# Final residual add moved from the Vector engine to an accumulating GpSimd DMA into the output, with the store, buffer-reuse and gate waits reworked around it

A Trainium2 kernel in raw Bass, reviewed for correctness before it was run.

## The reference

~~~python
import numpy as np
import jax
import jax.numpy as jnp
def _softmax(x, axis=-1):
    return jax.nn.softmax(x, axis=axis)
def _gelu(x):
    return jax.nn.gelu(x, approximate=True)
def _silu(x):
    return jax.nn.silu(x)
def _sigmoid(x):
    return jax.nn.sigmoid(x)
def _layernorm(x, axis=-1, eps=1e-05):
    m = jnp.mean(x, axis=axis, keepdims=True)
    v = jnp.var(x, axis=axis, keepdims=True)
    return (x - m) / jnp.sqrt(v + eps)
def _scatter_add(tgt, idx, src, axis=0):
    return tgt.at[idx].add(src)
def _segment_sum(src, seg, n):
    return jax.ops.segment_sum(src, seg, n)
kernel_name = 'mk_adaln_d1_jaxref_r2_c5599c'
def setup_inputs(seed: int=0):
    np.random.seed(seed)
    _w = jnp.asarray
    def _L0_attn_setup():
        import jax, jax.numpy as jnp
        import numpy as np
        DT = 0.01
        OMEGA_MAX = 100.0
        key = jax.random.key(seed)
        ks = jax.random.split(key, 7)
        B, T, D, M = (4, 2048, 512, 64)
        N = 2 * M
        u = jax.random.normal(ks[0], (B, T, D), dtype=jnp.float32)
        W_omega = jax.random.normal(ks[1], (M, D), dtype=jnp.float32) * 0.02
        b_omega = jnp.ones((M,), dtype=jnp.float32)
        W_zeta = jax.random.normal(ks[2], (M, D), dtype=jnp.float32) * 0.02
        b_zeta = jnp.zeros((M,), dtype=jnp.float32)
        W_B = jax.random.normal(ks[3], (N, D), dtype=jnp.float32) * (0.1 / np.sqrt(D))
        b_B = jnp.zeros((N,), dtype=jnp.float32)
        C = jax.random.normal(ks[4], (D, N), dtype=jnp.float32) * 0.01
        D_mat = jax.random.normal(ks[5], (D, D), dtype=jnp.float32) * 0.01
        return dict(u=u, W_omega=W_omega, b_omega=b_omega, W_zeta=W_zeta, b_zeta=b_zeta, W_B=W_B, b_B=b_B, C=C, D_mat=D_mat)
    _L0_attn_in = _L0_attn_setup()
    def _L0_ffn_setup():
        import jax, jax.numpy as jnp
        import numpy as np
        DIM = 512
        def _reference_tuple_inner(x, W_r, W_k, W_v, mu_r, mu_k):
            B, T, C = x.shape
            x_prev = jnp.concatenate([jnp.zeros((B, 1, C), x.dtype), x[:, :-1, :]], axis=1)
            xr = mu_r * x + (1.0 - mu_r) * x_prev
            xk = mu_k * x + (1.0 - mu_k) * x_prev
            r = jax.nn.sigmoid(jnp.einsum('btc,dc->btd', xr, W_r))
            k = jnp.einsum('btc,dc->btd', xk, W_k)
            k_act = jnp.square(jax.nn.relu(k))
            out = r * jnp.einsum('btc,dc->btd', k_act, W_v)
            new_state = x[:, -1, :]
            return (out, new_state)
        key = jax.random.key(seed)
        ks = jax.random.split(key, 6)
        B, T, C = (8, 1024, DIM)
        x = jax.random.normal(ks[0], (B, T, C), dtype=jnp.float32)
        s = 1.0 / np.sqrt(C)
        W_r = jax.random.uniform(ks[1], (C, C), jnp.float32, -s, s)
        W_k = jax.random.uniform(ks[2], (C, C), jnp.float32, -s, s)
        W_v = jax.random.uniform(ks[3], (C, C), jnp.float32, -s, s)
        mu_r = jax.random.uniform(ks[4], (C,), jnp.float32)
        mu_k = jax.random.uniform(ks[5], (C,), jnp.float32)
        return {'x': x, 'W_r': W_r, 'W_k': W_k, 'W_v': W_v, 'mu_r': mu_r, 'mu_k': mu_k}
    _L0_ffn_in = _L0_ffn_setup()
    _L0_c = _w((lambda *s: np.random.randn(*s).astype(np.float32) * 0.05)(4, 512))
    _L0_wmod = _w((lambda *s: np.random.randn(*s).astype(np.float32) * 0.05)(512, 6 * 512) * 512 ** (-0.5))
    _d = {'L0_attn_u': _L0_attn_in['u'], 'L0_attn_W_omega': _L0_attn_in['W_omega'], 'L0_attn_b_omega': _L0_attn_in['b_omega'], 'L0_attn_W_zeta': _L0_attn_in['W_zeta'], 'L0_attn_b_zeta': _L0_attn_in['b_zeta'], 'L0_attn_W_B': _L0_attn_in['W_B'], 'L0_attn_b_B': _L0_attn_in['b_B'], 'L0_attn_C': _L0_attn_in['C'], 'L0_attn_D_mat': _L0_attn_in['D_mat'], 'L0_ffn_W_r': _L0_ffn_in['W_r'], 'L0_ffn_W_k': _L0_ffn_in['W_k'], 'L0_ffn_W_v': _L0_ffn_in['W_v'], 'L0_ffn_mu_r': _L0_ffn_in['mu_r'], 'L0_ffn_mu_k': _L0_ffn_in['mu_k'], 'L0_c': _L0_c, 'L0_wmod': _L0_wmod}
    _x0 = _d['L0_attn_u']
    _d['L0_attn_u'] = jax.random.normal(jax.random.fold_in(jax.random.key(seed), 1), (4, 2048, 512), dtype=_x0.dtype)
    del _x0
    return _d
def reference(L0_attn_u, L0_attn_W_omega, L0_attn_b_omega, L0_attn_W_zeta, L0_attn_b_zeta, L0_attn_W_B, L0_attn_b_B, L0_attn_C, L0_attn_D_mat, L0_ffn_W_r, L0_ffn_W_k, L0_ffn_W_v, L0_ffn_mu_r, L0_ffn_mu_k, L0_c, L0_wmod):
    def _L0_attn_ref(u, W_omega, b_omega, W_zeta, b_zeta, W_B, b_B, C, D_mat):
        import jax, jax.numpy as jnp
        import numpy as np
        DT = 0.01
        OMEGA_MAX = 100.0
        B, T, D = u.shape
        M = W_omega.shape[0]
        omega = jax.nn.softplus(jnp.einsum('btd,md->btm', u, W_omega) + b_omega)
        omega = jnp.clip(omega, 0.0001, OMEGA_MAX)
        zeta = jax.nn.sigmoid(jnp.einsum('btd,md->btm', u, W_zeta) + b_zeta)
        A = omega * omega
        S = 1.0 / (1.0 + DT * DT * A)
        d = 1.0 - zeta
        F = jnp.einsum('btd,nd->btn', u, W_B) + b_B
        def step(x, inp):
            A_t, S_t, d_t, F_t = inp
            z = x[:, :M]
            y = x[:, M:]
            z_new = d_t * (S_t * z - DT * A_t * S_t * y)
            y_new = d_t * (DT * S_t * z + S_t * y)
            x_new = jnp.concatenate([z_new, y_new], axis=-1) + F_t
            return (x_new, x_new)
        x0 = jnp.zeros((B, 2 * M), dtype=u.dtype)
        tm = lambda a: jnp.swapaxes(a, 0, 1)
        _, xs = jax.lax.scan(step, x0, (tm(A), tm(S), tm(d), tm(F)))
        xs = jnp.swapaxes(xs, 0, 1)
        y = jnp.einsum('btn,dn->btd', xs, C) + jnp.einsum('bte,de->btd', u, D_mat)
        return y
    def _L0_ffn_ref(x, W_r, W_k, W_v, mu_r, mu_k):
        import jax, jax.numpy as jnp
        import numpy as np
        DIM = 512
        def _reference_tuple_inner(x, W_r, W_k, W_v, mu_r, mu_k):
            B, T, C = x.shape
            x_prev = jnp.concatenate([jnp.zeros((B, 1, C), x.dtype), x[:, :-1, :]], axis=1)
            xr = mu_r * x + (1.0 - mu_r) * x_prev
            xk = mu_k * x + (1.0 - mu_k) * x_prev
            r = jax.nn.sigmoid(jnp.einsum('btc,dc->btd', xr, W_r))
            k = jnp.einsum('btc,dc->btd', xk, W_k)
            k_act = jnp.square(jax.nn.relu(k))
            out = r * jnp.einsum('btc,dc->btd', k_act, W_v)
            new_state = x[:, -1, :]
            return (out, new_state)
        return _reference_tuple_inner(x, W_r, W_k, W_v, mu_r, mu_k)[0]
    x = L0_attn_u
    mod = (_silu(L0_c) @ L0_wmod).reshape(L0_c.shape[0], 6, 1, -1)
    sa, ca, ga, sb, cb, gb = (mod[:, 0], mod[:, 1], mod[:, 2], mod[:, 3], mod[:, 4], mod[:, 5])
    ga = (2 * (ga >= 0) - 1) * jnp.maximum(jnp.abs(ga), 0.25)
    gb = (2 * (gb >= 0) - 1) * jnp.maximum(jnp.abs(gb), 0.25)
    h = _layernorm(x, axis=-1) * (1 + ca) + sa
    x = x + ga * _L0_attn_ref(h, L0_attn_W_omega, L0_attn_b_omega, L0_attn_W_zeta, L0_attn_b_zeta, L0_attn_W_B, L0_attn_b_B, L0_attn_C, L0_attn_D_mat)
    h = _layernorm(x, axis=-1) * (1 + cb) + sb
    x = x + gb * _L0_ffn_ref(h, L0_ffn_W_r, L0_ffn_W_k, L0_ffn_W_v, L0_ffn_mu_r, L0_ffn_mu_k)
    return x
_drawn_inputs = setup_inputs
def setup_inputs(seed=0):
    import zlib
    import numpy as np
    out = dict(_drawn_inputs(seed))
    spreads = {'L0_attn_b_omega': (1.0, 0.6), 'L0_attn_b_zeta': (0.0, 0.8), 'L0_attn_b_B': (0.0, 0.8)}
    factors = {'L0_attn_W_omega': 8.0,
     'L0_attn_W_zeta': 8.0,
     'L0_attn_W_B': 8.0,
     'L0_attn_C': 8.0,
     'L0_ffn_W_r': 8.0,
     'L0_ffn_W_k': 3.042,
     'L0_ffn_W_v': 2.768,
     'L0_ffn_mu_r': 8.0,
     'L0_ffn_mu_k': 5.032}
    for name, (base, spread) in spreads.items():
        noise = np.random.default_rng([zlib.crc32(name.encode()), seed]).standard_normal(out[name].shape)
        drawn = base * np.exp(spread * noise) if base else spread * noise
        out[name] = jnp.asarray(drawn.astype(out[name].dtype))
    for name, factor in factors.items():
        out[name] = (out[name] * factor).astype(out[name].dtype)
    return out
~~~

## The kernel before

This version passed the check below.

Parts that the change does not touch are left out, as marked.

~~~python
from contextlib import ExitStack
import numpy as np
import concourse.bass as bass
from concourse import mybir
F32 = mybir.dt.float32
F32R = mybir.dt.float32r
ALU = mybir.AluOpType
ACT = mybir.ActivationFunctionType
B, T, D, M = 4, 2048, 512, 64
P = 128
KC = D // P
CHUNK, UNIT, HALF = 512, 256, 256
CPB = T // CHUNK
UPB = T // UNIT
NCHUNK, NUNIT = B * CPB, B * UPB
TPU, TPC = UNIT // P, CHUNK // P
TOP = 4
DT, OMEGA_MIN, OMEGA_MAX, EPS, GATE_MIN = 0.01, 1e-4, 100.0, 1e-5, 0.25
EXP_CAP = 1e30
A_K, A_R, B_K, B_R, FIRST_K, FIRST_R, SHIFT, NTAB = 0, 4, 8, 12, 16, 20, 24, 28
STEP_ZETA, STEP_OMEGA, STEP_RECIPROCAL = 1, 3, 5
STEP_PREFIX = STEP_RECIPROCAL + 11 + 4 * (TOP - 1) + 5 * ((HALF >> TOP).bit_length() - 1)
STEP_ROOTS = STEP_PREFIX + 6
STEPS = STEP_ROOTS + 2 * (TOP - 1) + 5
EDGES = 2 + 3 * (UPB - 1)
WARM = (20, 8)
def build(nc, d):
    ctx = ExitStack()
    with ctx:
        def sb(name, shape, dt=F32):
            return ctx.enter_context(nc.sbuf_tensor(name, shape, dt))
        def sem(name):
            return ctx.enter_context(nc.semaphore(name))
# ... lines 34 to 68 left out
        h = [[sb(f"h_{n}{i}", [P, KC, CHUNK], F32R) for n in ("hi", "lo")] for i in range(2)]
        x2 = sb("x2", [P, 4, TPU, D])
        sum2 = sb("sum2", [P, 2, TPU])
        neg_mean2 = sb("neg_mean2", [P, 2, TPU])
# ... lines 73 to 78 left out
        with nc.sbuf_tensor("stage_mix", [P, 2, KC, D], F32) as stage_mix:
            pass
        mixs = [[sb(f"mix_{n}_{w}", [P, KC, UNIT], F32R) for w in ("hi", "lo")] for n in "kr"]
        with nc.sbuf_tensor("stage_kk", [P, KC, D], F32) as stage_kk:
            pass
        kks = [sb(f"kk_{m}", [P, KC, UNIT], F32R) for m in ("hi", "lo")]
        with nc.sbuf_tensor("stage_out", [P, KC, D], F32) as stage_out:
            pass
        xn2 = sb("xn2", [P, TPU, D])
        rt = sb("rt", [P, TPU, D])
        kk = sb("kk", [P, 2, 2 * UNIT])
        om_pos = sb("om_pos", [P, HALF])
# ... lines 91 to 101 left out
        xss = [sb(f"xs_{m}", [P, CHUNK], F32R) for m in ("hi", "lo")]
        x2_a, x2_b = (x2[:, i:i + 2].rearrange("p a t n -> p (a t) n") for i in (0, 2))
        mix_place = mix_full[:, :].rearrange("p a k t -> p (a k t)").rearrange("p (k n) -> p k n", k=KC)
        STAGE = {"sa": x2_a, "ca": x2_b, "proj": kk[:, :, :].rearrange("p a (c t) -> p (a c) t", c=2),
                 "wd": stage_out, "wc": xs, "ga": x2_a, "gb": mix_place, "cb": stage_mix[:, 1], "sb": mix_place,
                 "wk": stage_mix[:, 0], "wr": x2_b, "wv": stage_kk}
        def banks(name):
            return ctx.enter_context(nc.psum_tensor(name, [P, 2, 512], F32))
# ... lines 110 to 142 left out
        s_h = sem("s_h")
        s_h_hi, s_h_lo = sem("s_h_hi"), sem("s_h_lo")
        s_p = sem("s_p")
        s_pev = sem("s_pev")
        s_wexp = sem("s_wexp")
        s_softln = sem("s_softln")
        s_hh = sem("s_hh")
        s_y_bias = sem("s_y_bias")
        s_rec = sem("s_rec")
        s_xs = sem("s_xs")
        s_xs_hi, s_xs_lo = sem("s_xs_hi"), sem("s_xs_lo")
        s_x2in = [sem(f"s_x2in{r}") for r in range(4)]
        s_cd = sem("s_cd")
        s_gated = sem("s_gated")
        s_x2 = sem("s_x2")
        s_mean2, s_sq2, s_var2 = sem("s_mean2"), sem("s_sq2"), sem("s_var2")
        s_rstd2 = sem("s_rstd2")
        s_xn2 = sem("s_xn2")
        s_t2 = sem("s_t2")
        s_prev = sem("s_prev")
        s_edge = sem("s_edge")
        s_mix = sem("s_mix")
        s_mix_hi = [sem("s_mix_k_hi"), sem("s_mix_r_hi")]
        s_mix_lo = [sem("s_mix_k_lo"), sem("s_mix_r_lo")]
        s_k, s_r, s_v = sem("s_k"), sem("s_r"), sem("s_v")
        s_relu, s_kk = sem("s_relu"), sem("s_kk")
        s_kk_hi, s_kk_lo = sem("s_kk_hi"), sem("s_kk_lo")
        s_rt = sem("s_rt")
        s_rv = sem("s_rv")
        s_rvg = sem("s_rvg")
        s_out = sem("s_out")
        s_stored = sem("s_stored")
        x_rows = d["x"].rearrange("(q i p) n -> q p i n", p=P, i=TPC)
        x_units = d["x"].rearrange("(u i p) n -> u p i n", p=P, i=TPU)
        out_units = d["out"].rearrange("(u i p) n -> u p i n", p=P, i=TPU)
        rows = d["gate_rows"]
        rows_spread = rows.rearrange("g b (q n) -> g (b q) n", n=B * D // P)
        def mod_piece(v):
            return d["wmod"][:, v * D:(v + 1) * D].rearrange("(k p) n -> p k n", p=P)
        def weight_piece(name):
            return d[name].rearrange("(k p) n -> p k n", p=P)
        f0_rows = f0[0:B, :, :, :].rearrange("p q i t -> p q (i t)")
        ROW = {"sa": f0_rows[:, 0, :], "ca": f0_rows[:, 1, :], "cb": f0_rows[:, 1, :], "sb": rt[0:B, 0, :]}
        MOD_PART = {"sa": 0, "ca": 1, "ga": 2, "sb": 3, "cb": 4, "gb": 5}
        WEIGHTS = {"proj": proj, "wd": wd, "wc": wc, "wk": wk, "wr": wr, "wv": wv}
        def h_done(q, k):
            return q * KC + k + 1 - (2 if q else 0)
        block = ctx.enter_context(nc.Block())
        @block.sync
        def _(sp):
            def x0_half(i):
                sp.dma_start(x_in[:, 2 * i:2 * i + 2, :], x_rows[0][:, 2 * i:2 * i + 2, :]).then_inc(s_x0[i], 16)
            def mod_in(what):
                sp.dma_start(STAGE[what][:, :, :], mod_piece(MOD_PART[what])).then_inc(s_in[what], 16)
            def weight_in(what):
                sp.dma_start(STAGE[what][:, :, :], weight_piece(what)).then_inc(s_in[what], 16)
            sp.dma_start(c_in[:, :, :], d["c"]).then_inc(s_c, 16)
            x0_half(0)
            mod_in("sa")
            x0_half(1)
            for small, name in ((ident[:, :], "ident"), (scan_bias[:, :], "scan_bias"), (mu[:, :, :], "mu")):
# ... lines 204 to 221 left out
            for g in range(2):
                sp.dma_start(rows[g], kk[0:B, g, :]).then_inc(s_rows, 16)
            sp.wait_ge(s_mod["ga"], 1)
            for u in range(2):
                sp.dma_start(x2[:, u], x_units[u]).then_inc(s_x2in[u], 16)
            sp.wait_ge(s_rows, 32)
            for g in range(2):
                sp.dma_start(gate_cols[:, 0, g, :], rows_spread[g]).then_inc(s_gate_in, 16)
            weight_in("wv")
            sp.wait_ge(s_gate, 1)
            for g in range(2):
                sp.dma_start(rows_spread[g], gate_cols[:, 0, g, :]).then_inc(s_rows, 16)
            sp.wait_ge(s_rows, 64)
            sp.dma_start(gate_a[:, :], rows[0, 0:1, :].partition_broadcast(P)).then_inc(s_gate_a, 16)
            sp.dma_start(gate_b[:, :], rows[1, 0:1, :].partition_broadcast(P)).then_inc(s_gate_b, 16)
            sp.wait_ge(s_t1, 2 * KC)
            sp.dma_start(x_in[:, :, :], x_rows[2]).then_inc(s_xin, 16)
            sp.wait_ge(s_weight_hi["wr"], 1)
            sp.wait_ge(s_weight_lo["wr"], 1)
            sp.dma_start(x2[:, 2], x_units[2]).then_inc(s_x2in[2], 16)
            sp.wait_ge(s_t1, 3 * KC)
            sp.dma_start(x_in[:, :, :], x_rows[3]).then_inc(s_xin, 16)
            sp.sem_inc(s_stored, 16)
            for u in range(NUNIT):
                b, s = u // UPB, u % UPB
                if s == 6 and b + 1 < B:
                    sp.wait_ge(s_gated, (b + 1) * (UPB * TPU))
                    sp.dma_start(gate_a[:, :], rows[0, b + 1:b + 2, :].partition_broadcast(P)).then_inc(s_gate_a, 16)
                if u + 3 < NUNIT:
                    sp.wait_ge(s_stored, u * 16 + 16)
                    sp.dma_start(x2[:, (u + 3) % 4], x_units[u + 3]).then_inc(s_x2in[(u + 3) % 4], 16)
                if s % 2 == 1 and u // 2 + 4 < NCHUNK:
                    q = u // 2 + 4
                    sp.wait_ge(s_t1, q * KC)
                    sp.dma_start(x_in[:, :, :], x_rows[q]).then_inc(s_xin, 16)
                sp.wait_ge(s_out, u * TPU + 2 * TPU)
                sp.dma_start(out_units[u], x2[:, u % 4]).then_inc(s_stored, 16)
                if s + 1 == UPB and b + 1 < B:
                    sp.dma_start(gate_b[:, :], rows[1, b + 1:b + 2, :].partition_broadcast(P)).then_inc(s_gate_b, 16)
            sp.wait_ge(s_stored, 16 * (NUNIT + 1))
        @block.tensor
        def _(pe):
            def product(out, act, weight, acc0=True, acc1=True, last=None, passes=((0, 0), (0, 1), (1, 0))):
                n = len(act[0])
                mm = None
                for a, w in passes:
                    if (a, w) == passes[2] and last is not None:
                        pe.wait_ge(*last)
                    for k in range(n):
                        mm = pe.matmul(out, act[a][k], weight[w][k],
                                       start=acc0 and a == 0 and w == 0 and k == 0,
                                       stop=acc1 and (a, w) == passes[2] and k == n - 1)
                return mm
            def t1_blocks(q, ks):
                for k in ks:
                    for i in range(TPC):
                        mm = pe.transpose(ps_pt[:, k % 2, i * P:(i + 1) * P],
                                          x_in[:, i, k * P:(k + 1) * P], ident[:, :])
                    mm.then_inc(s_t1, 1)
            def projections(q):
                h_q = h[q % 2]
                pe.wait_ge(s_h_hi, q * KC + KC)
                pe.wait_ge(s_h_lo, q * KC + KC)
                for m in range(2):
                    product(ps_pt[:, m, :],
                            [[proj[w][:, k, m * P:(m + 1) * P] for k in range(KC)] for w in range(2)],
                            [[h_q[w][:, k, :] for k in range(KC)] for w in range(2)]).then_inc(s_p, 1)
            def h_part(u, banks, tiles=range(TPU)):
                h_q, at = h[(u // 2) % 2], (u % 2) * UNIT
# ... lines 291 to 299 left out
            def t2_blocks(u):
                pe.wait_ge(s_xn2, u * TPU + TPU)
                for k in range(KC):
                    for i in range(TPU):
# ... lines 304 to 403 left out
            def v_product(u):
                pe.wait_ge(s_kk_hi, u * 2 + 2)
                pe.wait_ge(s_kk_lo, u * 2 + 2)
                if u == 0:
                    pe.wait_ge(s_weight_lo["wv"], 1)
                if u + 1 < NUNIT and u != 1:
                    pe.wait_ge(s_mix, u * 2 * KC + 4 * KC)
                else:
                    pe.wait_ge(s_rv, u * TPU + TPU)
                for i in range(TPU):
                    product(ps_tv[:, i, :],
# ... lines 415 to 426 left out
            def transposed_mixes_in(u):
                pe.wait_ge(s_rv, u * TPU)
                t2_blocks(u)
            pe.wait_ge(s_gated, 2 * TPU)
# ... lines 431 to 445 left out
            h_part(3, ps_cd)
            pe.wait_ge(s_rv, 3 * TPU)
            t2_blocks(2)
            states_part(3, ps_cd)
            rest_transposed_in(3)
            for u in range(2, NUNIT):
                q = u // 2
                k_product(u)
                if u + 1 < NUNIT:
                    transposed_mixes_in(u + 1)
                if u % 2 == 0:
                    if q + 2 < NCHUNK:
                        projections(q + 2)
                    r_product(u)
                    if u + 2 < NUNIT:
                        cd_product(u + 2)
                else:
                    if u + 2 < NUNIT:
                        cd_product(u + 2)
                    if q + 3 < NCHUNK:
# ... lines 466 to 471 left out
        def _(act):
# ... lines 473 to 488 left out
            def statistics2(u):
                act.wait_ge(s_x2, u * TPU + TPU)
                act.activation(neg_mean2[:, u % 2, :], sum2[:, u % 2, :], ACT.Identity, scale=-1.0 / D)\
                   .then_inc(s_mean2, 1)
                act.wait_ge(s_mean2, u + 1)
                squares(x2[:, u % 4], neg_mean2[:, u % 2], square_out2, sq2[:, u % 2], u * TPU, s_sq2)
            def normalise1(q, tiles=range(TPC)):
                act.wait_ge(s_norm_bias1, q + 1)
# ... lines 497 to 606 left out
                                                scale=cur_m[:, beta + k:beta + k + 1])
                    mm.then_inc(s_prev, 1)
            def mix_high(u, n):
                if u:
                    act.wait_ge((s_k, s_r)[n], u * 2)
                elif n == 0:
                    act.wait_ge(s_weight_lo["wk"], 2)
                for j in range(2):
                    act.wait_ge(s_mix, u * 2 * KC + KC * j + 2 * n + 2)
                    act.activation(mixs[n][0][:, 2 * j:2 * j + 2, :], mix[n][:, 2 * j:2 * j + 2, :], ACT.Identity)\
                       .then_inc(s_mix_hi[n], 1)
            def relu(u):
                if u:
                    act.wait_ge(s_kk_lo, u * 2)
                for i in range(2):
                    act.wait_ge(s_k, u * 2 + i + 1)
                    act.activation(kk[:, i, :], ps_kr[:, i, :], ACT.Relu).then_inc(s_relu, 1)
            def relu_squared(u):
                for i in range(2):
                    act.wait_ge(s_relu, u * 2 + i + 1)
                    act.activation(kk[:, i, :], kk[:, i, :], ACT.Square).then_inc(s_kk, 1)
                if u:
                    act.wait_ge(s_v, u * TPU)
                else:
                    act.wait_ge(s_weight_lo["wv"], 1)
                for i in range(2):
                    act.wait_ge(s_kk, u * 2 + i + 1)
                    act.activation(kks[0][:, 2 * i:2 * i + 2, :], kk[:, i, :].rearrange("p (c t) -> p c t", c=2),
                                   ACT.Identity).then_inc(s_kk_hi, 1)
            def tanh(u):
                act.wait_ge(s_out, u * TPU + TPU)
                for i in range(TPU):
                    act.wait_ge(s_r, u * TPU + i + 1)
                    act.activation(rt[:, i, :], ps_kr[:, i, :], ACT.Tanh, scale=0.5).then_inc(s_rt, 1)
            def weight_high(what):
                act.wait_ge(s_in[what], 48 if what == "proj" else 16)
                hi = WEIGHTS[what][0]
                src = STAGE[what]
                if what == "wc":
                    act.activation(hi[:, :], src[:, :], ACT.Identity).then_inc(s_weight_hi[what], 1)
                else:
                    act.activation(hi[:, :, :], src[:, :, :], ACT.Identity).then_inc(s_weight_hi[what], 1)
            def mod_row_out(what, row):
                act.wait_ge(s_mod[what], 1)
                if what == "cb":
                    act.wait_ge(s_cols["ca"], 1)
                if what == "sb":
                    act.wait_ge(s_weight_lo["wd"], 1)
                act.activation(ROW[what], row, ACT.Identity).then_inc(s_row_of[what], 1)
            def row_out(what, row, place):
                act.wait_ge(s_mod[what], 1)
                act.wait_ge(s_weight_lo["proj"], 1)
                act.activation(place, row, ACT.Identity).then_inc(s_row, 1)
            act.sem_inc(s_rt, TPU)
            act.wait_ge(s_c, 16)
            act.activation(silu_c[:, :, :], c_in[:, :, :], ACT.Exp, scale=-1.0).then_inc(s_silu, 1)
            act.wait_ge(s_const, 48)
            act.activation(y_bias[:, :], scan_bias[:, 3:4], ACT.Identity, scale=1.0 / DT).then_inc(s_y_bias, 1)
            mod_row_out("sa", ps_tv[0:B, 0, :])
            normalise1(0, (0, 1))
            weight_high("proj")
# ... lines 668 to 725 left out
            statistics2(3)
            for u in range(2, NUNIT):
                q = u // 2
                next_mix, next_cd, next_t1 = u + 1 < NUNIT, u + 2 < NUNIT, q + 3 < NCHUNK
                relu(u)
                if next_mix:
# ... lines 732 to 765 left out
        def _(dve):
# ... lines 767 to 830 left out
            def residual(u, banks=ps_cd, gated=xn2):
# ... lines 832 to 841 left out
                for i in range(TPU):
                    dve.wait_ge(s_gated, u * TPU + i + 1)
                    dve.scalar_tensor_tensor(x2[:, r, i, :], gated[:, i, :], 1.0, x2[:, r, i, :], ALU.mult, ALU.add,
                                             accum_out=sum2[:, u % 2, i:i + 1]).then_inc(s_x2, 1)
                    yield
            def normalise2(u):
                dve.wait_ge(s_rstd2, u + 1)
                for i in range(TPU):
                    dve.tensor_scalar(xn2[:, i, :], x2[:, u % 4, i, :], neg_mean2[:, u % 2, i:i + 1],
                                      rstd2[:, u % 2, i:i + 1], ALU.add, ALU.mult).then_inc(s_xn2, 1)
                    yield
            def statistics1(q):
                dve.wait_ge(s_xin, q * 16)
                dve.wait_ge(s_norm_bias1, q)
                done = (q - 2) * TPC
                for i in range(TPC):
                    dve.bn_stats(bn_parts[:, i, :], x_in[:, i, :]).then_inc(s_bn, 1)
                    yield
                for i in range(TPC):
                    dve.wait_ge(s_bn, done + i + 1)
                    dve.bn_aggr(bn[:, i, :], bn_parts[:, i, :]).then_inc(s_sq1, 1)
                    yield
                dve.wait_ge(s_sq1, q * TPC + TPC)
                dve.tensor_scalar(neg_mean1[:, :], bn[:, :, 0], -1.0, None, ALU.mult).then_inc(s_mean1, 1)
                yield
            def gated_tanh(u):
                if u % UPB == 0:
                    dve.wait_ge(s_gate_b, u // UPB * 16 + 16)
                for i in range(TPU):
                    dve.wait_ge(s_rt, u * TPU + TPU + i + 1)
                    dve.scalar_tensor_tensor(rt[:, i, :], rt[:, i, :], 1.0, gate_b[:, :], ALU.add, ALU.mult)\
                       .then_inc(s_rvg, 1)
                    yield
            def read_out(u):
                for i in range(TPU):
                    dve.wait_ge(s_v, u * TPU + i + 1)
                    dve.wait_ge(s_rvg, u * TPU + i + 1)
                    dve.tensor_tensor(rt[:, i, :], ps_tv[:, i, :], rt[:, i, :], ALU.mult).then_inc(s_rv, 1)
                    yield
            def add_out(u):
                for i in range(TPU):
                    dve.wait_ge(s_rv, u * TPU + TPU + i + 1)
                    dve.tensor_tensor(x2[:, u % 4, i, :], x2[:, u % 4, i, :], rt[:, i, :], ALU.add).then_inc(s_out, 1)
                    yield
            def tmp(t, *shape):
                n = int(np.prod(shape))
                if len(shape) == 3:
                    return t[:, 0:n].rearrange("p (a b c) -> p a b c", a=shape[0], b=shape[1])
                return t[:, 0:n].rearrange("p (a b) -> p a b", a=shape[0])
            def recurrence(q):
                base, s, f = q * STEPS, q % CPB, f0[:, q % 2]
                def after(n):
                    dve.wait_ge(s_rec, base + n)
                dve.wait_ge(s_pev, q + 1)
                dve.tensor_scalar(ze[:, :], ze[:, :], EXP_CAP, 1.0, ALU.min, ALU.add).then_inc(s_rec, 1)
                yield
                dve.wait_ge(s_softln, q + 1)
                dve.tensor_tensor(om_pos[:, :], om_pos[:, :], om_exp[:, :], ALU.add).then_inc(s_rec, 1)
                yield
                after(2)
                dve.tensor_scalar(om_pos[:, :], om_pos[:, :], OMEGA_MIN, OMEGA_MAX, ALU.max, ALU.min)\
                   .then_inc(s_rec, 1)
                yield
                dve.wait_ge(s_hh, q + 1)
                after(STEP_ZETA)
                dve.scalar_tensor_tensor(ze[:, :], hh[:, :], 1.0, ze[:, :], ALU.add, ALU.mult).then_inc(s_rec, 1)
                yield
                after(STEP_RECIPROCAL - 1)
                dve.reciprocal(ee[:, :], ze[:, :]).then_inc(s_rec, 1)
                yield
                n, c = STEP_RECIPROCAL, HALF // 2
                e1, e2, h1, h2 = (a[:, i:HALF:2] for a in (ee, hh) for i in range(2))
                f1, f2 = f[:, :, 0:HALF:2], f[:, :, 1:HALF:2]
                m = tree[1]
# ... lines 916 to 1047 left out
            def run(*steps):
                for g in steps:
                    for _ in g:
                        pass
            def take(steps, count):
                for _ in range(count):
                    next(steps, None)
            def beside(steps, main, per):
                for _ in main:
                    take(steps, per)
            prep = [0]
            def then(ins):
# ... lines 1060 to 1072 left out
                then(dve.scalar_tensor_tensor(size, g, -1.0, g, ALU.mult, ALU.max))
                yield
                after_prep()
                then(dve.tensor_scalar(size, size, GATE_MIN, None, ALU.max))
                then(dve.tensor_scalar(sign[:, 0], sign[:, 0], -1.0, 1.0, ALU.add, ALU.mult))
                then(dve.tensor_scalar(sign[:, 1], sign[:, 1], -1.0, 0.5, ALU.add, ALU.mult))
                yield
                after_prep()
                dve.tensor_tensor(g, sign, size, ALU.mult).then_inc(s_gate, 1)
                yield
            def mixer_table():
                shift = tab_m[:, :, SHIFT:SHIFT + KC]
                then(dve.tensor_scalar(one_minus_mu[:, :, :], mu[:, :, :], -1.0, 1.0, ALU.mult, ALU.add))
                columns("cb", ps_tv[:, 1, :], cb1[:, :, :], 1.0, s_tab_m)
                columns("sb", ps_tv[:, 0, :], shift, 0.0, s_tab_m)
                yield
                after_prep()
                dve.wait_ge(s_tab_m, 2)
                for at, a, col in ((A_R, cb1, mu[:, 0:1, :]), (A_K, cb1, mu[:, 1:2, :]),
                                   (B_R, cb1, one_minus_mu[:, 0:1, :]), (B_K, cb1, one_minus_mu[:, 1:2, :]),
                                   (FIRST_R, None, mu[:, 0:1, :]), (FIRST_K, None, mu[:, 1:2, :])):
                    src = shift if a is None else a[:, :, :]
                    then(dve.tensor_tensor(tab_m[:, :, at:at + KC], src, col.broadcast_to([P, B, KC]), ALU.mult))
                    yield
                after_prep()
                new_columns(0, tab_m, cur_m, s_cur_m)
                yield
            dve.memset(warm[:, :], 1.0).then_inc(s_warm, 1)
            then(dve.memset(state[:, 2, :], 1.0))
            dve.sem_inc(s_rv, TPU)
            dve.sem_inc(s_out, TPU)
            dve.wait_ge(s_silu, 1)
            then(dve.tensor_scalar(silu_c[:, :, :], silu_c[:, :, :], EXP_CAP, 1.0, ALU.min, ALU.add))
            after_prep()
            then(dve.reciprocal(silu_c[:, :, :], silu_c[:, :, :]))
            after_prep()
            dve.tensor_tensor(silu_c[:, :, :], silu_c[:, :, :], c_in[:, :, :], ALU.mult).then_inc(s_silu, 1)
            def half_low(what, half):
                dve.wait_ge(s_weight_hi[what], 1)
                (hi, lo), k = WEIGHTS[what], slice(2 * half, 2 * half + 2)
                low(lo[:, k, :], STAGE[what][:, k, :], hi[:, k, :], s_weight_lo[what])
            def weight_low(what):
                dve.wait_ge(s_weight_hi[what], 1)
                hi, lo = WEIGHTS[what]
                src = STAGE[what]
                if what == "wc":
                    low(lo[:, :], src[:, :], hi[:, :], s_weight_lo[what])
                else:
                    low(lo[:, :, :], src[:, :, :], hi[:, :, :], s_weight_lo[what])
            for i in range(TPC):
                dve.wait_ge(s_x0[i // 2], 16)
                dve.bn_stats(bn_parts[:, i, :], x_in[:, i, :]).then_inc(s_bn, 1)
            for i in range(TPC):
                dve.wait_ge(s_bn, i + 1)
                dve.bn_aggr(bn[:, i, :], bn_parts[:, i, :]).then_inc(s_sq1, 1)
            dve.wait_ge(s_sq1, TPC)
            dve.tensor_scalar(neg_mean1[:, :], bn[:, :, 0], -1.0, None, ALU.mult).then_inc(s_mean1, 1)
            dve.wait_ge(s_mean1, 1)
            dve.wait_ge(s_rstd1, 1)
            for i in (2, 3):
                mm = dve.tensor_scalar(x_in[:, i, :], x_in[:, i, :], neg_mean1[:, i:i + 1], rstd1[:, i:i + 1],
# ... lines 1134 to 1157 left out
            dve.wait_ge(s_f0, 1)
            rec, later = recurrence(0), recurrence(1)
            take(rec, 38)
            beside(rec, gates(), 3)
            run(rec)
            for half, s_hi, s_lo in ((0, s_xs_first_hi, s_xs_first_lo), (1, s_xs_hi, s_xs_lo)):
                run(h_low(1, (2 * half, 2 * half + 1)))
                cols = slice(half * HALF, (half + 1) * HALF)
                dve.wait_ge(s_hi, 1)
                low(xss[1][:, cols], xs[:, cols], xss[0][:, cols], s_lo)
            run(residual(0))
            run(mixer_table())
            half_low("wk", 0)
            run(normalise2(0))
            half_low("wk", 1)
            first_residual = residual(1, ps_kr, rt)
            take(first_residual, 2)
            run(mixes(0))
            run(mix_low(0, 0))
            run(first_residual)
            weight_low("wr")
            run(mix_low(0, 1))
            run(normalise2(1))
            take(later, 16)
            weight_low("wv")
            take(later, 3)
            beside(later, mixes(1), 1)
            run(k_low(0))
            beside(later, gated_tanh(0), 1)
            run(mix_low(1, 0))
            run(h_low(2, (0, 1)))
            run(mix_low(1, 1))
            beside(later, read_out(0), 1)
            run(h_low(2, (2, 3)))
            beside(later, add_out(0), 1)
            beside(later, k_low(1), 2)
            run(later)
            later = recurrence(2)
            run(statistics1(3))
            run(states_low(1))
            run(gated_tanh(1))
            take(later, 3)
            run(residual(2))
            run(read_out(1))
            take(later, 2)
            run(normalise2(2))
            take(later, 8)
            beside(later, add_out(1), 2)
            run(mixes(2))
            run(mix_low(2, 0))
            beside(later, residual(3), 1)
            run(mix_low(2, 1))
            beside(later, h_low(3, (0, 1)), 1)
            run(normalise2(3))
            beside(later, h_low(3, (2, 3)), 1)
            rec = later
            for u in range(2, NUNIT):
                q, b, s = u // 2, u // UPB, u % UPB
                next_mix, next_cd, next_t1 = u + 1 < NUNIT, u + 2 < NUNIT, q + 3 < NCHUNK
                if s + 1 == UPB and next_mix:
                    new_columns(b + 1, tab_m, cur_m, s_cur_m)
                if u % 2 == 0:
                    if u > 2:
                        beside(rec, read_out(u - 1), 2)
                        beside(rec, add_out(u - 1), 2)
                    if next_t1:
                        beside(rec, statistics1(q + 3), 1)
                    if next_mix:
                        beside(rec, mixes(u + 1), 1)
                    beside(rec, k_low(u), 2)
                    run(rec)
                    rec = recurrence(q + 2) if q + 2 < NCHUNK else iter(())
                    if next_mix:
                        run(mix_low(u + 1, 0))
                    if next_cd:
                        run(states_low(q + 1))
                    run(gated_tanh(u))
                    if next_mix:
                        run(mix_low(u + 1, 1))
                    take(rec, 1)
                    if next_cd:
                        run(residual(u + 2))
                    take(rec, 2)
                    out_of_banks = read_out(u)
                    take(out_of_banks, 1)
                    take(rec, 2)
                    run(out_of_banks)
                    if next_cd:
                        beside(rec, normalise2(u + 2), 1)
                    take(rec, 4)
                else:
                    if s // 2 + 3 == CPB and next_t1:
                        new_columns(b + 1, tab_h, cur_h, s_cur_h)
                    beside(rec, add_out(u - 1), 2)
                    if next_mix:
                        beside(rec, mixes(u + 1), 1)
                    if next_cd:
                        beside(rec, residual(u + 2), 1)
                    beside(rec, k_low(u), 1)
                    if next_mix:
                        run(mix_low(u + 1, 0))
                    if next_t1:
                        beside(rec, h_low(q + 3, (0, 1)), 1)
                    if next_mix:
                        run(mix_low(u + 1, 1))
                    if next_cd:
                        beside(rec, normalise2(u + 2), 1)
                    beside(rec, gated_tanh(u), 1)
                    if next_t1:
                        beside(rec, h_low(q + 3, (2, 3)), 1)
            run(read_out(NUNIT - 1))
            run(add_out(NUNIT - 1))
        @block.gpsimd
        def _(pool):
            def rstd_of(sq, var, rstd, index, s_sq, s_var, s_rstd):
                n = sq.shape[1]
                pool.wait_ge(s_sq, index * n + n)
                pool.tensor_scalar(var[:, :], sq[:, :], 1.0 / D, EPS, ALU.mult, ALU.add).then_inc(s_var, 1)
                pool.wait_ge(s_var, index + 1)
                pool.tensor_tensor(rstd[:, :], var[:, :], minus_half[:, 0:n], ALU.pow).then_inc(s_rstd, 1)
            def rstd1_of(q):
                if 1 <= q <= 2:
                    rstd_of(sq1, var1, rstd1, q, s_sq1, s_var1, s_rstd1)
                else:
                    pool.wait_ge(s_sq1, q * TPC + TPC)
                    pool.tensor_scalar(var1[:, :], bn[:, :, 1], 1.0, EPS, ALU.mult, ALU.add).then_inc(s_var1, 1)
                    pool.wait_ge(s_var1, q + 1)
                    pool.tensor_tensor(rstd1[:, :], var1[:, :], minus_half[:, :], ALU.pow).then_inc(s_rstd1, 1)
                pool.wait_ge(s_rstd1, q + 1)
                pool.wait_ge(s_mean1, q + 1)
                pool.tensor_tensor(norm_bias1[:, :], neg_mean1[:, :], rstd1[:, :], ALU.mult).then_inc(s_norm_bias1, 1)
            def rstd2_of(u):
                rstd_of(sq2[:, u % 2], var2[:, u % 2], rstd2[:, u % 2], u, s_sq2, s_var2, s_rstd2)
            pool.memset(minus_half[:, :], -0.5).then_inc(s_pool_const, 1)
            pool.wait_ge(s_pool_const, 1)
            rstd1_of(0)
            rstd1_of(1)
            rstd2_of(0)
            rstd2_of(1)
            rstd1_of(2)
            rstd1_of(3)
            rstd2_of(2)
            rstd2_of(3)
            for u in range(2, NUNIT):
                q = u // 2
                if u % 2 == 0 and q + 3 < NCHUNK:
                    rstd1_of(q + 3)
                if u + 2 < NUNIT:
                    rstd2_of(u + 2)
def kernel(**inputs):
    import concourse.bacc as bacc
    from concourse.bass_utils import run_bass_kernel_spmd
    def a(name):
        return np.asarray(inputs["L0_" + name])
    def t(w):
        return np.ascontiguousarray(w.T)
    b_b = a("attn_b_B")
    arrays = {
        "x": a("attn_u").reshape(B * T, D),
        "c": np.ascontiguousarray(a("c").T.reshape(KC, P, B).transpose(1, 0, 2)),
        "ident": np.eye(P, dtype=np.float32),
        "scan_bias": np.ascontiguousarray(np.stack(
            [np.tile(v, 2) for v in (a("attn_b_omega"), a("attn_b_zeta"), b_b[:M], b_b[M:])], axis=1)),
        "mu": np.ascontiguousarray(np.stack(
            [a("ffn_mu_r").reshape(KC, P).T, a("ffn_mu_k").reshape(KC, P).T], axis=1)),
        "wmod": a("wmod"),
        "w_omega": t(a("attn_W_omega")), "w_zeta": t(a("attn_W_zeta")), "w_b": t(a("attn_W_B")),
        "wd": t(a("attn_D_mat")), "wc": t(a("attn_C")),
        "wk": t(a("ffn_W_k")), "wr": t(a("ffn_W_r")), "wv": t(a("ffn_W_v")),
    }
    arrays = {k: np.ascontiguousarray(v) for k, v in arrays.items()}
    nc = bacc.Bacc("TRN2", target_bir_lowering=False, num_devices=1, dynamic_dma_scratch_size=1024)
    dram = {k: nc.dram_tensor(f"in_{k}", v.shape, F32, kind="ExternalInput").ap() for k, v in arrays.items()}
    dram["gate_rows"] = nc.dram_tensor("gate_rows", [2, B, D], F32, kind="Internal").ap()
    dram["out"] = nc.dram_tensor("out", [B * T, D], F32, kind="ExternalOutput").ap()
    build(nc, dram)
    r = run_bass_kernel_spmd(nc, [{f"in_{k}": v for k, v in arrays.items()}], core_ids=[0])
    return np.asarray(r.results[0]["out"]).reshape(B, T, D)
~~~

## The change

The last step of each unit, `x2 + rt`, leaves the Vector engine. SP stores the mid-layer residual `x2` to `out` as soon as it exists. GpSimd then adds the gated feed-forward result `rt` onto the same rows with `accum_op=ALU.add`. Waits that used to hang on `s_out` are replaced by `s_x2`, `s_xn2`, `s_rvg`, `s_stored` and the new `s_added`, which frees two Vector instructions per unit.

~~~diff
--- before.py
+++ after.py
@@ -169,9 +169,9 @@
         s_kk_hi, s_kk_lo = sem("s_kk_hi"), sem("s_kk_lo")
         s_rt = sem("s_rt")
         s_rv = sem("s_rv")
         s_rvg = sem("s_rvg")
-        s_out = sem("s_out")
+        s_added = sem("s_added")
         s_stored = sem("s_stored")
         x_rows = d["x"].rearrange("(q i p) n -> q p i n", p=P, i=TPC)
         x_units = d["x"].rearrange("(u i p) n -> u p i n", p=P, i=TPU)
         out_units = d["out"].rearrange("(u i p) n -> u p i n", p=P, i=TPU)
@@ -248,16 +248,18 @@
                     sp.wait_ge(s_gated, (b + 1) * (UPB * TPU))
                     sp.dma_start(gate_a[:, :], rows[0, b + 1:b + 2, :].partition_broadcast(P)).then_inc(s_gate_a, 16)
                 if u + 3 < NUNIT:
                     sp.wait_ge(s_stored, u * 16 + 16)
+                    sp.wait_ge(s_xn2, u * TPU)
                     sp.dma_start(x2[:, (u + 3) % 4], x_units[u + 3]).then_inc(s_x2in[(u + 3) % 4], 16)
                 if s % 2 == 1 and u // 2 + 4 < NCHUNK:
                     q = u // 2 + 4
                     sp.wait_ge(s_t1, q * KC)
                     sp.dma_start(x_in[:, :, :], x_rows[q]).then_inc(s_xin, 16)
-                sp.wait_ge(s_out, u * TPU + 2 * TPU)
+                sp.wait_ge(s_x2, u * TPU + TPU)
                 sp.dma_start(out_units[u], x2[:, u % 4]).then_inc(s_stored, 16)
                 if s + 1 == UPB and b + 1 < B:
+                    sp.wait_ge(s_rvg, u * TPU + TPU)
                     sp.dma_start(gate_b[:, :], rows[1, b + 1:b + 2, :].partition_broadcast(P)).then_inc(s_gate_b, 16)
             sp.wait_ge(s_stored, 16 * (NUNIT + 1))
         @block.tensor
         def _(pe):
@@ -633,9 +635,9 @@
                     act.wait_ge(s_kk, u * 2 + i + 1)
                     act.activation(kks[0][:, 2 * i:2 * i + 2, :], kk[:, i, :].rearrange("p (c t) -> p c t", c=2),
                                    ACT.Identity).then_inc(s_kk_hi, 1)
             def tanh(u):
-                act.wait_ge(s_out, u * TPU + TPU)
+                act.wait_ge(s_added, u * 16)
                 for i in range(TPU):
                     act.wait_ge(s_r, u * TPU + i + 1)
                     act.activation(rt[:, i, :], ps_kr[:, i, :], ACT.Tanh, scale=0.5).then_inc(s_rt, 1)
             def weight_high(what):
@@ -877,13 +879,8 @@
                     dve.wait_ge(s_v, u * TPU + i + 1)
                     dve.wait_ge(s_rvg, u * TPU + i + 1)
                     dve.tensor_tensor(rt[:, i, :], ps_tv[:, i, :], rt[:, i, :], ALU.mult).then_inc(s_rv, 1)
                     yield
-            def add_out(u):
-                for i in range(TPU):
-                    dve.wait_ge(s_rv, u * TPU + TPU + i + 1)
-                    dve.tensor_tensor(x2[:, u % 4, i, :], x2[:, u % 4, i, :], rt[:, i, :], ALU.add).then_inc(s_out, 1)
-                    yield
             def tmp(t, *shape):
                 n = int(np.prod(shape))
                 if len(shape) == 3:
                     return t[:, 0:n].rearrange("p (a b c) -> p a b c", a=shape[0], b=shape[1])
@@ -1099,9 +1096,8 @@
                 yield
             dve.memset(warm[:, :], 1.0).then_inc(s_warm, 1)
             then(dve.memset(state[:, 2, :], 1.0))
             dve.sem_inc(s_rv, TPU)
-            dve.sem_inc(s_out, TPU)
             dve.wait_ge(s_silu, 1)
             then(dve.tensor_scalar(silu_c[:, :, :], silu_c[:, :, :], EXP_CAP, 1.0, ALU.min, ALU.add))
             after_prep()
             then(dve.reciprocal(silu_c[:, :, :], silu_c[:, :, :]))
@@ -1188,9 +1184,9 @@
             run(h_low(2, (0, 1)))
             run(mix_low(1, 1))
             beside(later, read_out(0), 1)
             run(h_low(2, (2, 3)))
-            beside(later, add_out(0), 1)
+            take(later, 2)
             beside(later, k_low(1), 2)
             run(later)
             later = recurrence(2)
             run(statistics1(3))
@@ -1201,9 +1197,9 @@
             run(read_out(1))
             take(later, 2)
             run(normalise2(2))
             take(later, 8)
-            beside(later, add_out(1), 2)
+            take(later, 4)
             run(mixes(2))
             run(mix_low(2, 0))
             beside(later, residual(3), 1)
             run(mix_low(2, 1))
@@ -1218,9 +1214,9 @@
                     new_columns(b + 1, tab_m, cur_m, s_cur_m)
                 if u % 2 == 0:
                     if u > 2:
                         beside(rec, read_out(u - 1), 2)
-                        beside(rec, add_out(u - 1), 2)
+                        take(rec, 4)
                     if next_t1:
                         beside(rec, statistics1(q + 3), 1)
                     if next_mix:
                         beside(rec, mixes(u + 1), 1)
@@ -1247,9 +1243,9 @@
                     take(rec, 4)
                 else:
                     if s // 2 + 3 == CPB and next_t1:
                         new_columns(b + 1, tab_h, cur_h, s_cur_h)
-                    beside(rec, add_out(u - 1), 2)
+                    take(rec, 4)
                     if next_mix:
                         beside(rec, mixes(u + 1), 1)
                     if next_cd:
                         beside(rec, residual(u + 2), 1)
@@ -1265,9 +1261,8 @@
                     beside(rec, gated_tanh(u), 1)
                     if next_t1:
                         beside(rec, h_low(q + 3, (2, 3)), 1)
             run(read_out(NUNIT - 1))
-            run(add_out(NUNIT - 1))
         @block.gpsimd
         def _(pool):
             def rstd_of(sq, var, rstd, index, s_sq, s_var, s_rstd):
                 n = sq.shape[1]
@@ -1285,8 +1280,12 @@
                     pool.tensor_tensor(rstd1[:, :], var1[:, :], minus_half[:, :], ALU.pow).then_inc(s_rstd1, 1)
                 pool.wait_ge(s_rstd1, q + 1)
                 pool.wait_ge(s_mean1, q + 1)
                 pool.tensor_tensor(norm_bias1[:, :], neg_mean1[:, :], rstd1[:, :], ALU.mult).then_inc(s_norm_bias1, 1)
+            def add_out(u):
+                pool.wait_ge(s_stored, u * 16 + 32)
+                pool.wait_ge(s_rv, u * TPU + 2 * TPU)
+                pool.dma_start(out_units[u], rt[:, :, :], accum_op=ALU.add).then_inc(s_added, 16)
             def rstd2_of(u):
                 rstd_of(sq2[:, u % 2], var2[:, u % 2], rstd2[:, u % 2], u, s_sq2, s_var2, s_rstd2)
             pool.memset(minus_half[:, :], -0.5).then_inc(s_pool_const, 1)
             pool.wait_ge(s_pool_const, 1)
@@ -1295,16 +1294,20 @@
             rstd2_of(0)
             rstd2_of(1)
             rstd1_of(2)
             rstd1_of(3)
+            add_out(0)
             rstd2_of(2)
+            add_out(1)
             rstd2_of(3)
             for u in range(2, NUNIT):
                 q = u // 2
                 if u % 2 == 0 and q + 3 < NCHUNK:
                     rstd1_of(q + 3)
                 if u + 2 < NUNIT:
                     rstd2_of(u + 2)
+                add_out(u)
+            pool.wait_ge(s_added, NUNIT * 16)
 def kernel(**inputs):
     import concourse.bacc as bacc
     from concourse.bass_utils import run_bass_kernel_spmd
     def a(name):
~~~

## The check

The check is the build for the chip, then a run in the instruction-level simulator with its race detector on. The run must end, and the outputs must be finite and agree with the reference within bounds. The ways it can end:

A. it passes
B. a data race: two accesses to the same memory (SBUF, PSUM or DRAM) that nothing orders, a PSUM bank conflict among them
C. a semaphore race: a wait that different increments can meet, or an increment or clear that is not ordered with a wait and can change what the wait sees
D. deadlock or hang: instructions wait on each other for ever, whether the build finds the cycle, the simulator stops, or the run times out
E. NaN or inf turns up in an output or on the way
F. wrong values: finite, but they differ from the reference by more than the check allows
G. a read of memory that was never written or still holds another tile's data, or an access out of bounds
H. the build refuses the kernel: no space, an operand or instruction that the hardware rules do not allow, or a check of the builder such as low-precision accumulation
I. the chip stops the program with an error

## The review, before the run

Constants: NUNIT = 32, UPB = 8, TPU = 2, KC = 4.

**`x2` ring.** Load u+3 refills the slot of unit u-1.
- Its readers after `residual(u-1)` are store u-1, the ACT squares and `normalise2(u-1)`.
- `sp.wait_ge(s_stored, u * 16 + 16)` covers the store, and the new `sp.wait_ge(s_xn2, u * TPU)` covers `normalise2`.
- The squares are covered through `s_sq2`, `s_rstd2` and `s_xn2`.
- Nothing writes the slot between `s_x2` and the store now. Safe.

**`rt`.** In each unit it is written by tanh, `gated_tanh` and `read_out`, then read by the accumulate DMA.
- The DMA waits `s_rv >= 2u+4`: a seed of 2 plus two per unit, so unit u is complete.
- `tanh(u)` waits `s_added >= 16u`, so accumulates 0..u-1 have landed.
- That chain also serialises the accumulates, so `s_added` never has two in flight. Safe.

**`gate_b`.** The early store no longer implies that `gated_tanh(u)` is done, and `sp.wait_ge(s_rvg, u * TPU + TPU)` restores that. `gate_a` keeps its `s_gated` wait. Safe.

**Recurrence pacing.** `take(later, 2)` and `take(rec, 4)` equal the steps the removed `beside` calls took.

**Deadlock.** Pool now blocks in `add_out`.
- In the loop, `tanh(u+1)` needs Pool to pass `rstd2_of(u+2)`. The old DVE order already forced `statistics2(u+2)` before that tanh.
- An odd store waits for `s_t1` of chunk u//2+3, which PE finishes in the same iteration.
- In the prologue, `add_out(0)` follows `rstd1_of(3)`, so `tanh(1)` now also waits for DVE `statistics1(3)`, which comes after `k_low(1)` and the rest of `recurrence(1)`. This is safe if ACT runs `relu_squared(1)` before `tanh(1)`. That order is in omitted lines but is the natural one.

**Build.**
- Accumulate is allowed on the GpSimd queue, both sides are fp32, and the shapes match at [128, 2, 512].
- `dynamic_dma_scratch_size=1024` is small. 256 runs over 16 engines give about 17 descriptors each, perhaps 33 on the read side, against 64 sixteen-byte entries. It probably fits.

**Numerics.** The same fp32 sum is formed. Each output row is stored before it is accumulated, so nothing uninitialised is read if that order holds.

**`s_stored`, the least trusted place.** It used to have only two kinds of wait: SP's own before the next load, and the final total of 528. Pool now waits on each intermediate value: `pool.wait_ge(s_stored, u * 16 + 32)`.

That value identifies store u only if store u+1 cannot be in flight before store u has landed. SP guarantees this solely through `sp.wait_ge(s_stored, u * 16 + 16)`, which sits inside `if u + 3 < NUNIT:` and so runs only for u <= 28.

At the tail:
- u = 28: SP waits 464 and issues store 28 after `s_x2 >= 58`.
- u = 29: no load and no `s_stored` wait. SP waits `s_x2 >= 60` and issues store 29.
- u = 30 and 31: likewise, on 62 and 64.

`s_x2` for unit 29 comes from `residual(29)` in DVE iteration 27. The latest accumulate ordered before it is 25, through `tanh(26)` and `gated_tanh(26)`. Units 30 and 31 reach only accumulate 27. No chain from the completion of store 28 leads to the issue of stores 29, 30 or 31.

Pool's wait for 480 in `add_out(28)` is therefore 464 plus 16 from any mix of these stores. The waits for 496 and 512 are ambiguous in the same way. The Trainium skill's DMA page says that transfers in flight sharing one semaphore can meet a count before the earlier one has landed, and that a queue does not order completions.

In simulated time store 28 likely finishes well before store 29 starts, so the values would come out right. A detector that works by ordering rather than timing should still object. The rest of the kernel keeps to that discipline: four `s_x2in` semaphores, split `s_x0`, one `s_in` per staged load. A detector that instead drops the ambiguous edge would report the same fault as a race on `out`.

Chances: A 0.20, B 0.07, C 0.60, D 0.06, E 0.005, F 0.015, G 0.01, H 0.035, I 0.005.

Forecast: C

## The result

The version failed with a semaphore race.

~~~text
SemaphoreRace: Pool (I-12651) waits for semaphore $217 s_stored >= 480, which can be met by SP (I-280) (incremented it to 480) and also by SP (I-284) (incremented it to 512): on hardware the wait may pass after either.
~~~

## The repair

A later version passed the same check. Against the failing version:

~~~diff
--- before.py
+++ after.py
@@ -165,19 +165,19 @@
         s_mix_hi = [sem("s_mix_k_hi"), sem("s_mix_r_hi")]
         s_mix_lo = [sem("s_mix_k_lo"), sem("s_mix_r_lo")]
         s_k, s_r, s_v = sem("s_k"), sem("s_r"), sem("s_v")
         s_relu, s_kk = sem("s_relu"), sem("s_kk")
         s_kk_hi, s_kk_lo = sem("s_kk_hi"), sem("s_kk_lo")
         s_rt = sem("s_rt")
         s_rv = sem("s_rv")
         s_rvg = sem("s_rvg")
         s_added = sem("s_added")
-        s_stored = sem("s_stored")
+        s_stored = [sem(f"s_stored{r}") for r in range(4)]
         x_rows = d["x"].rearrange("(q i p) n -> q p i n", p=P, i=TPC)
         x_units = d["x"].rearrange("(u i p) n -> u p i n", p=P, i=TPU)
         out_units = d["out"].rearrange("(u i p) n -> u p i n", p=P, i=TPU)
         rows = d["gate_rows"]
         rows_spread = rows.rearrange("g b (q n) -> g (b q) n", n=B * D // P)
         def mod_piece(v):
             return d["wmod"][:, v * D:(v + 1) * D].rearrange("(k p) n -> p k n", p=P)
         def weight_piece(name):
             return d[name].rearrange("(k p) n -> p k n", p=P)
@@ -235,38 +235,39 @@
             sp.dma_start(gate_a[:, :], rows[0, 0:1, :].partition_broadcast(P)).then_inc(s_gate_a, 16)
             sp.dma_start(gate_b[:, :], rows[1, 0:1, :].partition_broadcast(P)).then_inc(s_gate_b, 16)
             sp.wait_ge(s_t1, 2 * KC)
             sp.dma_start(x_in[:, :, :], x_rows[2]).then_inc(s_xin, 16)
             sp.wait_ge(s_weight_hi["wr"], 1)
             sp.wait_ge(s_weight_lo["wr"], 1)
             sp.dma_start(x2[:, 2], x_units[2]).then_inc(s_x2in[2], 16)
             sp.wait_ge(s_t1, 3 * KC)
             sp.dma_start(x_in[:, :, :], x_rows[3]).then_inc(s_xin, 16)
-            sp.sem_inc(s_stored, 16)
             for u in range(NUNIT):
                 b, s = u // UPB, u % UPB
                 if s == 6 and b + 1 < B:
                     sp.wait_ge(s_gated, (b + 1) * (UPB * TPU))
                     sp.dma_start(gate_a[:, :], rows[0, b + 1:b + 2, :].partition_broadcast(P)).then_inc(s_gate_a, 16)
                 if u + 3 < NUNIT:
-                    sp.wait_ge(s_stored, u * 16 + 16)
+                    if u:
+                        sp.wait_ge(s_stored[(u - 1) % 4], (u - 1) // 4 * 16 + 16)
                     sp.wait_ge(s_xn2, u * TPU)
                     sp.dma_start(x2[:, (u + 3) % 4], x_units[u + 3]).then_inc(s_x2in[(u + 3) % 4], 16)
                 if s % 2 == 1 and u // 2 + 4 < NCHUNK:
                     q = u // 2 + 4
                     sp.wait_ge(s_t1, q * KC)
                     sp.dma_start(x_in[:, :, :], x_rows[q]).then_inc(s_xin, 16)
                 sp.wait_ge(s_x2, u * TPU + TPU)
-                sp.dma_start(out_units[u], x2[:, u % 4]).then_inc(s_stored, 16)
+                sp.dma_start(out_units[u], x2[:, u % 4]).then_inc(s_stored[u % 4], 16)
                 if s + 1 == UPB and b + 1 < B:
                     sp.wait_ge(s_rvg, u * TPU + TPU)
                     sp.dma_start(gate_b[:, :], rows[1, b + 1:b + 2, :].partition_broadcast(P)).then_inc(s_gate_b, 16)
-            sp.wait_ge(s_stored, 16 * (NUNIT + 1))
+            for r in range(4):
+                sp.wait_ge(s_stored[r], 16 * (NUNIT // 4))
         @block.tensor
         def _(pe):
             def product(out, act, weight, acc0=True, acc1=True, last=None, passes=((0, 0), (0, 1), (1, 0))):
                 n = len(act[0])
                 mm = None
                 for a, w in passes:
                     if (a, w) == passes[2] and last is not None:
                         pe.wait_ge(*last)
                     for k in range(n):
@@ -1276,19 +1277,19 @@
                 else:
                     pool.wait_ge(s_sq1, q * TPC + TPC)
                     pool.tensor_scalar(var1[:, :], bn[:, :, 1], 1.0, EPS, ALU.mult, ALU.add).then_inc(s_var1, 1)
                     pool.wait_ge(s_var1, q + 1)
                     pool.tensor_tensor(rstd1[:, :], var1[:, :], minus_half[:, :], ALU.pow).then_inc(s_rstd1, 1)
                 pool.wait_ge(s_rstd1, q + 1)
                 pool.wait_ge(s_mean1, q + 1)
                 pool.tensor_tensor(norm_bias1[:, :], neg_mean1[:, :], rstd1[:, :], ALU.mult).then_inc(s_norm_bias1, 1)
             def add_out(u):
-                pool.wait_ge(s_stored, u * 16 + 32)
+                pool.wait_ge(s_stored[u % 4], u // 4 * 16 + 16)
                 pool.wait_ge(s_rv, u * TPU + 2 * TPU)
                 pool.dma_start(out_units[u], rt[:, :, :], accum_op=ALU.add).then_inc(s_added, 16)
             def rstd2_of(u):
                 rstd_of(sq2[:, u % 2], var2[:, u % 2], rstd2[:, u % 2], u, s_sq2, s_var2, s_rstd2)
             pool.memset(minus_half[:, :], -0.5).then_inc(s_pool_const, 1)
             pool.wait_ge(s_pool_const, 1)
             rstd1_of(0)
             rstd1_of(1)
             rstd2_of(0)
~~~

## Which parts matter

Each of these was run through the same check:

- only the part of the repair at lines 244 to 244 (from `sp.sem_inc(s_stored, 16)`) of the failing version: deadlocked ("DeadlockException: Deadlock detected! / simulate(): machine quiescent with 10 timeline(s) still parked — deadlock: /   core 0 I-100: parked on SemWait { wait: SyncWait { sync_type: semaphore, id: 217, ant_name: Some("s_stored"), wait_mode: sem_ge_imm, wait_value: Some(16), wait_reg: None }, receive_overhead_ns: 0 }")

## Why

`s_stored` is one counter for all 32 stores. It starts at 16 from `sp.sem_inc(s_stored, 16)`, and each `sp.dma_start(out_units[u], x2[:, u % 4]).then_inc(s_stored, 16)` adds 16. If the stores complete in order, store u brings it to 16u + 32: store 28 to 480, store 29 to 496, store 30 to 512, store 31 to 528.

Before the change, the printed code waited on this counter in two places. One is SP's own wait before a load. The other is the final wait for the full total. The change adds `pool.wait_ge(s_stored, u * 16 + 32)`, which needs each intermediate value to name one particular store.

A value names one store only if the next store cannot be issued before that one is complete. That comes from `sp.wait_ge(s_stored, u * 16 + 16)`, which holds SP until store u-1 is complete. The wait sits under `if u + 3 < NUNIT:`, so it runs for u = 0 to 28. At u = 28 SP waits for 464, then issues store 28. In trips 29, 30 and 31 SP waits only on `s_x2`, and no printed line ties those stores to the completion of store 28.

`add_out(28)` waits for 28 · 16 + 32 = 480. That is 464 plus any one completion among the last stores. It is the first Pool wait that is ambiguous: `add_out(27)` waits for 464, and store 28 is not issued until SP itself has seen 464.

The tool's message agrees. The increment to 480 is store 28 and the increment to 512 is store 30. The tail trips 29 and 30 each emit one wait and one store, which matches the step from I-280 to I-284.

**The repair.** `s_stored = [sem(f"s_stored{r}") for r in range(4)]` gives each `x2` slot its own counter, and store u increments `s_stored[u % 4]`. Pool's wait becomes `pool.wait_ge(s_stored[u % 4], u // 4 * 16 + 16)`.
- For units 28 to 31 this asks for 128, which is all eight stores of that counter, so no other store can supply it.
- For earlier units, store u+4 on the same counter is issued only after SP's load wait has seen store u complete.

This is a cure: the count now identifies the store whose rows are about to be accumulated onto.

The other edits follow from the split. The load wait is re-indexed to store u-1. The guard `if u:` replaces the seed. The final wait becomes four waits of 128. No line of the repair is unrelated.

**The part that was run.** Dropping only the seed deadlocks. In code order SP's wait for 16 in trip 0 comes first, and store 0 comes later in the same trip on the same engine. Among the printed `s_stored` waits only that one asks for 16, since Pool's smallest value is 32. SP therefore waits for a store that it can issue only after the wait. The seed did not cause the race; it fed trip 0 of the single-counter scheme.

A smaller repair would keep one counter and move `sp.wait_ge(s_stored, u * 16 + 16)` out of the `if`, so that stores 29 to 31 also wait for the store before them. Not run.

**Not settled.** Why the tool named the increment to 512 and not the one to 496 or 528 is not shown. No run separates the per-slot semaphores from the other edits.

## On a chip

Yes, harm is possible: the Trainium skill's page "DMA: Bandwidth & Descriptors" says that DMAs in flight on one semaphore can fill each other's count, and that a plain write landing inside an accumulate's read-modify-write is lost. By the code, Pool could then start accumulating onto the rows of unit 28 before store 28 has landed, and lose the add or read old bytes. How often the tail stores overlap so closely on a chip is not shown.

## The review in hindsight

The review was right, and it named the same wait and value as the tool. The step that decided it was the question which trips run the load wait: it "sits inside `if u + 3 < NUNIT:` and so runs only for u <= 28". Working trips 28 to 31 with numbers then gave 480 as 464 plus 16 "from any mix of these stores".

Two habits helped. It asked what the old waits on `s_stored` had needed and saw that a new reader of intermediate values needs more. It also refused to close the case on timing, noting that store 28 would probably finish first in simulated time but that nothing orders it.

It listed stores 29, 30 and 31 as rivals, while the tool named only the one to 512. That is consistent but confirms just one of the three. Its deadlock argument for the prologue rested on ACT lines that are left out. The tool reports the increment to 512, which is store 30's; by the printed waits that store comes after the prologue, so the failing run seems to have got past that part. The repaired version did finish.

## What to carry to other kernels

When a new engine starts to wait on intermediate values of a DMA semaphore, check that each value can be reached by one set of transfers only, on every trip. Look at the last trips first, where a guard such as `if u + 3 < NUNIT:` can drop the wait that kept the transfers one at a time. The repair here used one semaphore per slot together with a wait for the slot's previous transfer before its next one; check that both parts hold on every trip. Seeds and wait values must change together, because dropping a seed alone can leave an engine waiting for its own later instruction.
